# A change to a kernel

A Trainium2 kernel in raw Bass. Each change is traced through the code before it is run; then its result is given, and at the end why.

## The inputs

From the reference program:

~~~python
kernel_name = 'mk_gnn_preln_d2_gnn_r64_73597c'
_drawn_inputs = setup_inputs
def setup_inputs(seed: int=0):
    np.random.seed(seed)
    _w = jnp.asarray
    def _rec_inputs():
        import jax
        import jax.numpy as jnp
        _gk = jax.random.key(seed)
        x = -0.000202 + 1 * jax.random.normal(jax.random.fold_in(_gk, 1), (100000, 128), jnp.float32)
        src = jax.random.randint(jax.random.fold_in(_gk, 2), (50000,), 0, 100000, jnp.int32)
        dst = jax.random.randint(jax.random.fold_in(_gk, 3), (50000,), 0, 100000, jnp.int32)
        _o = jnp.argsort(dst, stable=True)
        src = src[_o]
        dst = dst[_o]
        edge_type_200 = jax.random.randint(jax.random.fold_in(_gk, 13), (50000,), 0, 200, jnp.int32)
        return (x, src, dst, edge_type_200)
    x, src, dst, edge_type_200 = _rec_inputs()
    def _L0_gnn_setup():
        import jax, jax.numpy as jnp
        import numpy as np
        N = 50000
        E = 500000
        R = 200
        DIN = 128
        DREL = 128
        DOUT = 128
        SLOPE = 0.01
        key = jax.random.key(seed)
        ks = jax.random.split(key, 6)
        x = jax.random.normal(ks[0], (N, DIN), dtype=jnp.float32)
        relation_embedding = jax.random.normal(ks[1], (R, DREL), dtype=jnp.float32)
        edge_index = jax.random.randint(ks[2], (2, E), 0, N, dtype=jnp.int32)
        edge_type = jax.random.randint(ks[3], (E,), 0, R, dtype=jnp.int32)
        W1 = jax.random.normal(ks[4], (2 * DIN + DREL, DOUT), dtype=jnp.float32) * 0.05
        b1 = jnp.zeros((DOUT,), dtype=jnp.float32)
        w2 = jax.random.normal(ks[5], (DOUT,), dtype=jnp.float32) * 0.05
        return {'x': x, 'relation_embedding': relation_embedding, 'W1': W1, 'b1': b1, 'w2': w2, 'edge_index': edge_index, 'edge_type': edge_type}
    _L0_gnn_all = _L0_gnn_setup()
    _L0_gnn_in = {k: v for k, v in _L0_gnn_all.items() if k in ('relation_embedding', 'W1', 'b1', 'w2')}
    del _L0_gnn_all
    def _L1_gnn_setup():
        import jax, jax.numpy as jnp
        import numpy as np
        N_NODES = 100000
        N_EDGES = 25000
        D_FEAT = 128
        key = jax.random.key(seed)
        k1, k2, k3 = jax.random.split(key, 3)
        feats = jax.random.normal(k1, (N_NODES, D_FEAT), dtype=jnp.float32)
        src = jax.random.randint(k2, (N_EDGES,), 0, N_NODES, dtype=jnp.int64)
        dst = jax.random.randint(k3, (N_EDGES,), 0, N_NODES, dtype=jnp.int64)
        return {'feats': feats, 'src': src, 'dst': dst}
    _L1_gnn_all = _L1_gnn_setup()
    _L1_gnn_in = {k: v for k, v in _L1_gnn_all.items() if k in ()}
    del _L1_gnn_all
    return {'x': x, 'src': src, 'dst': dst, 'edge_type_200': edge_type_200, 'L0_gnn_relation_embedding': _L0_gnn_in['relation_embedding'], 'L0_gnn_W1': _L0_gnn_in['W1'], 'L0_gnn_b1': _L0_gnn_in['b1'], 'L0_gnn_w2': _L0_gnn_in['w2']}
def setup_inputs(seed=0):
    import zlib
    import numpy as np
    out = dict(_drawn_inputs(seed))
    spreads = {'L0_gnn_b1': (0.0, 0.1)}
    factors = {'L0_gnn_w2': 6.054}
    for name, (base, spread) in spreads.items():
        noise = np.random.default_rng([zlib.crc32(name.encode()), seed]).standard_normal(out[name].shape)
        drawn = base * np.exp(spread * noise) if base else spread * noise
        out[name] = jnp.asarray(drawn.astype(out[name].dtype))
    for name, factor in factors.items():
        out[name] = (out[name] * factor).astype(out[name].dtype)
    return out
~~~

## The kernel

This version passes the check below. Parts that the changes do not touch are left out, as marked.

~~~python
import concourse.bass as bass
from concourse import mybir
from contextlib import ExitStack
P = 128
D = 128
GS = 16
BG = 4
NBLK = GS // BG
EPS = 1e-5
SLOPE = 0.01
FAR = float(2.0 ** 100)
SKIP = float(2 ** 20)
OFF = 200.0
def wait(engine, semaphore, value):
    if isinstance(value, int) and value <= 0:
        return
    engine.wait_ge(semaphore, value)
class Steps:
    def __init__(self, engine, semaphore, done):
        self.engine, self.semaphore, self.done = engine, semaphore, done
        self.n = 0
    def mark(self, instruction):
        self.n += 1
        instruction.then_inc(self.semaphore, 1)
    def settle(self):
        self.engine.wait_ge(self.semaphore, self.done + self.n)
    def then(self, instruction):
        self.mark(instruction)
        self.settle()
def general_path(nc, ctx, sem, buffers, x, src_e, dst_e, typ_e, out):
    f32, i32, u32 = mybir.dt.float32, mybir.dt.int32, mybir.dt.uint32
    ALU, ACT, AX = mybir.AluOpType, mybir.ActivationFunctionType, mybir.AxisListType.X
    ident, w1a, w1s, ub, relw, R, te_p, c_p, y_p, xe, ae, sel, rows, tiny = buffers
    N, T = x.shape[0], dst_e.shape[1] // P
    NP = -(-N // (GS * P)) * GS * P
    C = D + 1
    full, rest = N // P, N % P
    def table(name, n, m):
        return nc.dram_tensor(name, (n, m), f32, kind="Internal").ap()
    relw_d, c_d = table("relw_d", R, C), table("c_d", T * P, C)
    max_d, sum_d, agg_d, mid_d = table("max_d", NP, 1), table("sum_d", NP, C), table("agg_d", NP, C), table("mid_d", N, D)
    def flat(a, n):
        return a.rearrange("p a b -> p (a b)")[:, 0:n]
    w1b = flat(xe[:, 0, 0:2, :], C)
    cb, gathered, joined, ha = (flat(xe[:, 0, 2 * k:2 * k + 2, :], C) for k in (1, 2, 3, 4))
# ... lines 46 to 57 left out
        def __init__(self, dve, semaphore, turn, per):
            self.dve, self.semaphore, self.base, self.n = dve, semaphore, turn * per, 0
        def then(self, instruction):
            self.n += 1
            instruction.then_inc(self.semaphore, 1)
            self.dve.wait_ge(self.semaphore, self.base + self.n)
    class Roots:
        def __init__(self, name, per):
            self.per = per
            self.var, self.ln, self.root = sem(name + "_var"), sem(name + "_ln"), sem(name + "_root")
        def scalar_turn(self, act, t):
            for k in range(self.per):
                act.wait_ge(self.var, self.per * t + k + 1)
                nc.scalar.activation(log_var, tiny[:, 1, 5:6], ACT.Ln).then_inc(self.ln, 1)
                act.wait_ge(self.ln, self.per * t + k + 1)
                nc.scalar.activation(root0, log_var, ACT.Exp, scale=-0.5).then_inc(self.root, 1)
# ... lines 74 to 90 left out
    NORM = 9
    def tile_of(e, t):
        return e[:, bass.ds(t * P, P)].rearrange("o (p c) -> (o p) c", p=P)
    def rows_of(a, t, n=P):
        return a[bass.ds(t * P, n), :]
    def gather(into, a, at, n, moved):
        nc.gpsimd.indirect_dma_start(out=into, out_offset=None, in_=a,
                                     in_offset=bass.IndirectOffsetOnAxis(ap=at.bitcast(u32), axis=0),
                                     bounds_check=n, oob_is_err=False).then_inc(moved, 16)
    def scatter(a, at, from_, n, moved):
        nc.gpsimd.indirect_dma_start(out=a, out_offset=bass.IndirectOffsetOnAxis(ap=at.bitcast(u32), axis=0), in_=from_,
                                     in_offset=None, bounds_check=n, oob_is_err=False).then_inc(moved, 16)
# ... lines 103 to 105 left out
        def _(dve):
            v.memset(zeros, 0.0)
            v.memset(ones_row, -FAR)
            v.memset(cb, 0.0)
            v.memset(gathered, 0.0)
            v.memset(ha, 1.0)
            for k in range(2):
                v.memset(ae[:, k, :, :], 0.0)
            v.memset(rows[:, 0, :], 0.0)
            v.tensor_copy(w1b[:, 0:D], w1s[:, 1, :])
            v.tensor_copy(w1b[:, D:C], ub[:, :]).then_inc(ready, 1)
        @block.sync
        def _(sp):
            sp.wait_ge(ready, 1)
            sp.dma_start(relw_d[0:P, :], relw[:, 0, :]).then_inc(started, 16)
            sp.dma_start(relw_d[P:R, :], relw[0:R - P, 1, :]).then_inc(started, 16)
            with nc.sync.Fori(0, NP // (GS * P)) as t:
                sp.dma_start(max_d[bass.ds(t * GS * P, GS * P), :].rearrange("(p c) o -> p (c o)", p=P), ones_row[:, 0:GS]
                             ).then_inc(started, 16)
                for half in range(GS):
                    for a in (sum_d, agg_d):
                        sp.dma_start(a[bass.ds(t * GS * P + half * P, P), :], zeros[:, 0:C]).then_inc(started, 16)
            sp.wait_ge(started, 32 + NP // (GS * P) * 16 * (1 + 2 * GS))
    with nc.Block() as block:
        walk, inner, moved = sem("g_messages"), sem("g_messages_dve"), sem("g_messages_moved")
        K, KD = 151, 2 * NORM + 8
        roots = Roots("g_messages", 2)
        @block.sync
        def _(sp):
            sp.sem_inc(walk, 1)
            with nc.sync.Fori(0, T) as t:
                sp.wait_ge(walk, K * t + 1)
                for i, e in ((src_i, src_e), (dst_i, dst_e), (typ_i, typ_e)):
                    sp.dma_start(i, tile_of(e, t)).then_inc(walk, 16)
                sp.wait_ge(walk, K * t + 120)
                sp.dma_start(rows_of(c_d, t), cb).then_inc(walk, 16)
            sp.wait_ge(walk, K * T + 1)
# ... lines 143 to 160 left out
        def _(dve):
            with nc.vector.Fori(0, T) as t:
# ... lines 163 to 174 left out
                chain.then(v.tensor_scalar(other, cb[:, D:C], SLOPE, None, ALU.mult))
                v.tensor_tensor(cb[:, D:C], cb[:, D:C], other, ALU.max).then_inc(walk, 1)
                dve.wait_ge(walk, K * t + 119)
                chain.then(v.tensor_tensor(masked, c_p[:, 1, 0:P], mask, ALU.add))
# ... lines 179 to 183 left out
        def _(pe):
            with nc.tensor.Fori(0, T) as t:
                pe.wait_ge(walk, K * t + 114)
                nc.tensor.transpose(te_p[:, 0, 0:P], h_src, ident[:, :])
                nc.tensor.transpose(te_p[:, 0, P:2 * P], h_dst, ident[:, :])
                nc.tensor.transpose(c_p[:, 0, 0:P], dst_f.to_broadcast([P, P]), ident[:, :]).then_inc(walk, 1)
                pe.wait_ge(walk, K * t + 116)
                nc.tensor.matmul(y_p[:, 0, 0:C], hT[:, 0:P], w1a[:, :], start=True, stop=False)
                nc.tensor.matmul(y_p[:, 0, 0:C], hT[:, P:2 * P], w1b, start=False, stop=True).then_inc(walk, 1)
                pe.wait_ge(walk, K * t + 118)
                nc.tensor.transpose(c_p[:, 1, 0:P], cb[:, D:C].to_broadcast([P, P]), ident[:, :]).then_inc(walk, 1)
        @block.scalar
        def _(act):
            nc.scalar.preload_act_table_set("natural_log_exp_and_others")
            with nc.scalar.Fori(0, T) as t:
                roots.scalar_turn(act, t)
    with nc.Block() as block:
        walk, inner, moved = sem("g_sums"), sem("g_sums_dve"), sem("g_sums_moved")
        KS, KSD = 86, 5
        @block.sync
        def _(sp):
            sp.sem_inc(walk, 1)
            with nc.sync.Fori(0, T) as t:
                sp.wait_ge(walk, KS * t + 1)
                sp.dma_start(dst_i, tile_of(dst_e, t)).then_inc(walk, 16)
                sp.dma_start(cb, rows_of(c_d, t)).then_inc(walk, 16)
            sp.wait_ge(walk, KS * T + 1)
# ... lines 211 to 226 left out
        def _(dve):
            with nc.vector.Fori(0, T) as t:
# ... lines 229 to 237 left out
                dve.wait_ge(walk, KS * t + 70)
                chain.then(v.tensor_tensor(joined, y_p[:, 0, 0:C], gathered, ALU.add))
                assert chain.n == KSD, chain.n
                v.memset(other, 0.0).then_inc(walk, 1)
        @block.scalar
        def _(act):
            nc.scalar.preload_act_table_set("natural_log_exp_and_others")
            with nc.scalar.Fori(0, T) as t:
                act.wait_ge(walk, KS * t + 66)
                nc.scalar.activation(weight, shift, ACT.Exp).then_inc(walk, 1)
        @block.tensor
        def _(pe):
            with nc.tensor.Fori(0, T) as t:
                pe.wait_ge(walk, KS * t + 67)
                nc.tensor.transpose(c_p[:, 0, 0:P], dst_f.to_broadcast([P, P]), ident[:, :]).then_inc(walk, 1)
                pe.wait_ge(walk, KS * t + 69)
                nc.tensor.matmul(y_p[:, 0, 0:C], same, cb, start=True, stop=True).then_inc(walk, 1)
    def dense(name, a, sums, to, per, roots, arithmetic):
        walk, inner = sem(name), sem(name + "_dve")
        with nc.Block() as block:
            @block.sync
            def _(sp):
                def tile(t, n):
                    sp.wait_ge(walk, 49 * t + 1)
                    sp.dma_start(x_src[0:n, :], rows_of(a, t, n)).then_inc(walk, 16)
                    sp.dma_start(gathered[0:n, :], rows_of(sums, t, n)).then_inc(walk, 16)
                    sp.wait_ge(walk, 49 * t + 34)
                    sp.dma_start(rows_of(to, t, n), x_dst[0:n, :]).then_inc(walk, 16)
                sp.sem_inc(walk, 1)
                with nc.sync.Fori(0, full) as t:
                    tile(t, P)
                if rest:
                    tile(full, rest)
                sp.wait_ge(walk, 49 * (full + (rest > 0)) + 1)
            @block.vector
            def _(dve):
                def tile(t):
                    dve.wait_ge(walk, 49 * t + 33)
                    chain = Chain(dve, inner, t, per)
                    arithmetic(chain, roots, t)
                    assert chain.n == per, chain.n
                    v.memset(shift, 0.0).then_inc(walk, 1)
                with nc.vector.Fori(0, full) as t:
                    tile(t)
                if rest:
                    tile(full)
            @block.scalar
            def _(act):
                if roots is None:
                    return
                nc.scalar.preload_act_table_set("natural_log_exp_and_others")
                with nc.scalar.Fori(0, full) as t:
                    roots.scalar_turn(act, t)
                if rest:
                    roots.scalar_turn(act, full)
    def first_layer(chain, roots, t):
        chain.then(v.tensor_scalar(other, gathered[:, D:C], 0.5, None, ALU.max))
        chain.then(v.reciprocal(inverse, other))
        chain.then(v.tensor_scalar(h_src, gathered[:, 0:D], inverse, None, ALU.mult))
        chain.then(v.scalar_tensor_tensor(h_dst, h_src, SLOPE, h_src, ALU.mult, ALU.max))
        chain.then(v.tensor_tensor(x_dst, x_src, h_dst, ALU.add))
    dense("g_first", x, sum_d, mid_d, 5, None, first_layer)
    with nc.Block() as block:
        walk, inner, moved = sem("g_agg"), sem("g_agg_dve"), sem("g_agg_moved")
        KG, KGD = 85, NORM + 3
        roots = Roots("g_agg", 1)
        @block.sync
        def _(sp):
            sp.sem_inc(walk, 1)
            with nc.sync.Fori(0, T) as t:
                sp.wait_ge(walk, KG * t + 1)
                sp.dma_start(src_i, tile_of(src_e, t)).then_inc(walk, 16)
                sp.dma_start(dst_i, tile_of(dst_e, t)).then_inc(walk, 16)
            sp.wait_ge(walk, KG * T + 1)
        @block.gpsimd
        def _(pool):
            last_row = nc.gpsimd.to_reg(N - 1)
            with nc.gpsimd.Fori(0, T) as t:
                pool.wait_ge(walk, KG * t + 33)
                pool.sem_inc(turned, 1)
                gather(x_src, mid_d, src_i, last_row, moved)
                gather(gathered, agg_d, dst_i, last_row, moved)
                pool.wait_ge(moved, 48 * t + 32)
                pool.sem_inc(walk, 32)
# ... lines 322 to 327 left out
        def _(dve):
            with nc.vector.Fori(0, T) as t:
# ... lines 330 to 337 left out
                dve.wait_ge(walk, KG * t + 69)
                chain.then(v.tensor_tensor(joined, y_p[:, 0, 0:C], gathered, ALU.add))
                assert chain.n == KGD, chain.n
                v.memset(shift, 0.0).then_inc(walk, 1)
        @block.tensor
        def _(pe):
            with nc.tensor.Fori(0, T) as t:
                pe.wait_ge(walk, KG * t + 66)
                nc.tensor.transpose(c_p[:, 0, 0:P], dst_f.to_broadcast([P, P]), ident[:, :]).then_inc(walk, 1)
                pe.wait_ge(walk, KG * t + 68)
                nc.tensor.matmul(y_p[:, 0, 0:C], same, ha, start=True, stop=True).then_inc(walk, 1)
        @block.scalar
        def _(act):
            nc.scalar.preload_act_table_set("natural_log_exp_and_others")
            with nc.scalar.Fori(0, T) as t:
                roots.scalar_turn(act, t)
    def second_layer(chain, roots, t):
        norm_relu(chain, h_src, x_src, roots, t, 0)
        chain.then(v.tensor_scalar(other, gathered[:, D:C], 0.5, None, ALU.is_lt))
        chain.then(v.scalar_tensor_tensor(h_dst, h_src, other, gathered[:, 0:D], ALU.mult, ALU.add))
        chain.then(v.tensor_tensor(x_dst, x_src, h_dst, ALU.add))
    dense("g_second", mid_d, agg_d, out, NORM + 3, Roots("g_second", 1), second_layer)
UN = 3
UE = 2
NODES = UN * P
SLOTS = UE * P
QU = 4
XS = 13
XPRE = 5
HALF = 196
NIN = 6
XE = 16
CR = 32
TB = 2
LB = 8
SB_ = 8
LAG = 15
FOREIGN = 400.0
UG = 8
SPANS = ((0, 2), (1, 3), (3, 3), (5, 3), (6, 4), (8, 3), (10, 3), (12, 3), (14, 2))
UT = 5
TT = len(SPANS)
PG = 2 * UG
LB2 = 3
XE2 = 8
XS2 = 14
FIRST = (4, 2)
T_COUNT, T_CHAIN, T_WINDOW, T_APART = 60, 118, 150, 11
class Ring:
    def __init__(self, sem, name, slots, quantum):
        self.sems = [sem(f"{name}{s}") for s in range(slots)]
        self.slots, self.quantum = slots, quantum
    def of(self, n):
        return self.sems[n % self.slots]
    def count(self, n):
        return self.quantum * (n // self.slots + 1)
def gnn_two_layers(nc, x, src_e, dst_e, typ_e, rel, w1, b1, w2, out):
    f32, bf16, i32, u32 = mybir.dt.float32, mybir.dt.bfloat16, mybir.dt.int32, mybir.dt.uint32
    ALU, ACT, AX = mybir.AluOpType, mybir.ActivationFunctionType, mybir.AxisListType.X
    N = x.shape[0]
    W = dst_e.shape[1]
    EC = W // P
    R = rel.shape[0]
    RB = R - P
    RA = P - RB
    RC = 3 * RB - P
    C = D + 1
    NU = -(-N // NODES)
    NQ = -(-NU // QU)
    TC = 3
    TU = -(-NU // TC)
    assert TU * TC == NU and TU <= P and EC == 2 * HALF
    REST = N - (NU - 1) * NODES
    GROUPS = -(-N // P)
    NU2 = -(-GROUPS // UG)
    NP2 = NU2 // 2
    NG2 = NU2 * UG
    assert NU2 <= P and NG2 - 2 == GROUPS and NG2 - 2 == UN * NU - 1
    assert NU - (NQ - 1) * QU == 1 and P < REST < 2 * P
    tab_d = nc.dram_tensor("tab_d", (W, 3), f32, kind="Internal").ap()
    borders_d = nc.dram_tensor("borders_d", (NG2 + PG, 1), f32, kind="Internal").ap()
    scan_d = nc.dram_tensor("scan_d", (NU * UE, 4 * P), f32, kind="Internal").ap()
    place_d = nc.dram_tensor("place_d", (NU, SLOTS), bf16, kind="Internal").ap()
    types_d = nc.dram_tensor("types_d", (NU, SLOTS), bf16, kind="Internal").ap()
    x1_d = nc.dram_tensor("x1_d", (N, D), f32, kind="Internal").ap()
    ctx = ExitStack()
    with ctx:
        def sb(name, shape, dt):
            return ctx.enter_context(nc.sbuf_tensor(name, shape, dt))
        def pb(name, shape, dt):
            return ctx.enter_context(nc.psum_tensor(name, shape, dt))
        def sem(name):
            return ctx.enter_context(nc.semaphore(name))
# ... lines 431 to 456 left out
        pl2, skip2, idf2 = (spare2[0:NP2, k * P:(k + 1) * P] for k in range(3))
        idx_t = sb("idx_t", [P, UE * NU], u32)
        plc_t = sb("plc_t", [P, UE * NU], f32)
        none_t = sb("none_t", [P, UN * NU], f32)
        xn = sb("xn", [P, XS, QU * UN, D], f32)
        xe = sb("xe", [P, XE, UE, D], f32)
        an = sb("an", [P, 2, UN, D], f32)
        ae = sb("ae", [P, 2, UE, D], f32)
# ... lines 465 to 478 left out
        LC = max(LB * (UN + UE), LB2 * (UG + UT + 1))
# ... lines 480 to 507 left out
        x_in = Ring(sem, "x_in", XS2, 32)
        gathered = Ring(sem, "gathered", XE, 16 * UE)
        scratch = xn[:, :, :, :].rearrange("p a b c -> p (a b c)")
        taken = [0]
        def part(n, start=None):
            if start is not None:
                taken[0] = start
            at = taken[0]
            taken[0] += n
            assert taken[0] <= XS * QU * UN * D
            return scratch[:, at:at + n]
        def parts_of(a, q):
            at = q * QU * NODES
            if q < NQ - 1:
                half = QU * UN // 2
                return [(a[at + h * half * P:at + (h + 1) * half * P, :].rearrange("(g p) d -> p g d", p=P),
                         h * half, (h + 1) * half, P) for h in range(2)]
            return [(a[at:at + P, :].rearrange("(g p) d -> p g d", p=P), 0, 1, P),
                    (a[at + P:N, :].rearrange("(g p) d -> p g d", p=REST - P), 1, 2, REST - P)]
        def parts2_of(a, q):
            at = q * UG * P
            if q < NU2 - 1:
                half = UG // 2
                return [(a[at + h * half * P:at + (h + 1) * half * P, :].rearrange("(g p) d -> p g d", p=P),
                         h * half, (h + 1) * half, P) for h in range(2)]
            full = (N - at) // P
            return [(a[at:at + full * P, :].rearrange("(g p) d -> p g d", p=P), 0, full, P),
                    (a[at + full * P:N, :].rearrange("(g p) d -> p g d", p=N - at - full * P), full, full + 1, N - at - full * P)]
# ... lines 536 to 560 left out
        def half(a, e):
            return a[:, :, e * P:(e + 1) * P]
        first_p = s_p[0:TU, 0:2 * P]
        flag_p = s_p[0:1, 2 * P:2 * P + 1]
        def first_sync(sp):
            def first_x(q):
                for rows_, g0, g1, np_ in parts_of(x, q):
                    sp.dma_start(xn[0:np_, q, g0:g1, :], rows_).then_inc(x_in.of(q), 16)
            for to, from_, landed in ((dsti, dst_e, k_dst), (srci, src_e, k_edge), (typi, typ_e, k_edge)):
                sp.dma_start(to, from_.rearrange("o (p c) -> (o p) c", p=P)).then_inc(landed, 16)
# ... lines 571 to 588 left out
        def first_gpsimd(pool):
# ... lines 590 to 617 left out
            for e in range(UE):
                pool.wait_ge(k_idxc, e + 1)
                for u in range(FIRST[e]):
                    j = e * TU + u
                    g.indirect_dma_start(out=xe[:, u, e, :], out_offset=None, in_=x,
                                         in_offset=bass.IndirectOffsetOnAxis(ap=idx_t[:, j:j + 1], axis=0),
                                         bounds_check=last_row, oob_is_err=False).then_inc(gathered.of(u), 16)
        def first_tensor(pe):
            pe.wait_ge(k_const, 1)
# ... lines 627 to 647 left out
        def first_vector(dve):
# ... lines 649 to 659 left out
            steps.then(v.tensor_reduce(cnt1, less1, AX, ALU.add))
            steps.then(v.tensor_scalar(r1, cnt1, 1.0, 0.0, ALU.subtract, ALU.max))
            steps.then(v.tensor_scalar(r2, r1, float(HALF), None, ALU.mult))
            v.tensor_copy(row_at, r2).then_inc(k_row, 1)
# ... lines 664 to 670 left out
            def dot_w2(into, a, n):
                steps.then(v.tensor_tensor_reduce(out=junk[0:n, 0:D], in0=a, in1=w2b[0:n, :], scale=1.0, scalar=0.0,
                                                  op0=ALU.mult, op1=ALU.add, accum_out=into))
# ... lines 674 to 700 left out
            def rows_of(e):
                p, f = pl[:, :, e, 0:P], fo[:, :, e, 0:P]
                v.scalar_tensor_tensor(half(idf, e), f, SKIP, gwin[:, :, e, 0:P, 1], ALU.mult, ALU.add).then_inc(k_idx, 1)
                steps.then(v.scalar_tensor_tensor(half(far, e), f, SKIP, p, ALU.mult, ALU.add))
                v.tensor_scalar(half(pq, e), half(far, e), FOREIGN, None, ALU.min).then_inc(k_plc, 1)
            def tables_of(e):
                dve.wait_ge(k_plc, e + 1)
                v.tensor_copy(half(plb, e), half(pq, e)).then_inc(k_places, 1)
                v.tensor_copy(half(tyb, e), gwin[:, :, e, 0:P, 2]).then_inc(k_types, 1)
# ... lines 710 to 741 left out
        with ExitStack() as ctx2:
            class Layer:
                def __init__(self, n):
                    self.n = n
                    self.ahead = 3 - n
                    self.dve = sem(f"dve_{n}")
                    self.var = sem(f"var_{n}")
                    self.ln = sem(f"ln_{n}")
                    self.rstd0 = sem(f"rstd0_{n}")
                    self.rstd = sem(f"rstd_{n}")
                    self.nrm = sem(f"nrm_{n}")
                    self.sel = sem(f"sel_{n}")
                    self.y = sem(f"y_{n}")
                    self.x1 = sem(f"x1_{n}")
# ... lines 756 to 761 left out
            s_b, s_bT, s_d, s_w, s_sB, s_wT, s_al, s_soft = (sem(name) for name in ("b", "bT", "d", "w", "sB", "wT", "al", "soft"))
            def cut(sizes, most, total=NU):
                at, found = 0, []
                while at < total:
                    n = min(sizes[len(found)] if len(found) < len(sizes) else most, total - at)
                    found.append((at, at + n))
                    at += n
                return found
            def by_unit(batches):
                return {u: j for j, (lo, hi) in enumerate(batches) for u in range(lo, hi)}
            LNB, SMB = cut((2, 2, 4, 4) + 30 * (LB,) + (4, 2, 2, 1), LB), cut((), SB_)
            LN_OF, SM_OF = by_unit(LNB), by_unit(SMB)
            LNB2 = cut((1, 1, 2) + 28 * (LB2,) + (2, 2, 2, 1, 1, 1, 1), LB2, NU2)
            LN2_OF = by_unit(LNB2)
            SM_END = {hi - 1: k for k, (lo, hi) in enumerate(SMB)}
            PAIRS = -(-NU // 2)
            def statistics_steps(batches, ahead):
                units, ends = {}, {}
                done = None
                for j, (lo, hi) in enumerate(batches):
                    end = lo - ahead - (1 if hi == NU2 else 2)
                    if done is None:
                        done = end - (hi - lo)
                    for i, u in enumerate(range(lo, hi)):
                        units.setdefault(min(done + 1 + i * (end - done) // (hi - lo), end), []).append(u)
                    ends[end] = j
                    done = end
                return units, ends
# ... lines 790 to 793 left out
            def column(u, e):
                return (UE * (u // TU) + e) * TU + u % TU
            def xs_of(u):
                return xn[:, u // QU % XS, u % QU * UN:(u % QU + 1) * UN, :]
            def xe_of(u):
                return xe[:, u % XE, :, :]
            def valid(u):
                return 0 <= u < NU
            xgroups = xn[:, :, :, :].rearrange("p a b d -> p (a b) d")
            etiles = xe[:, :, :, :].rearrange("p a b d -> p (a b) d")
            def xs2_of(u):
                at = QU * UN + UG * (u % XS2)
                return xgroups[:, at:at + UG, :]
            def xe2_of(u):
                k = u % XE2
                return etiles[:, UT * k:UT * (k + 1), :] if k < 6 else xgroups[:, UT * (k - 6):UT * (k - 5), :]
            def groups2(u):
                return UG if u < NU2 - 1 else UG - 2
            def tiles2(u):
                return UT - u % 2 if u < NU2 - 1 else TT - UT - 1
            def span_of(u, k):
                first, n = SPANS[k]
                lo, hi = u % 2 * UG, u % 2 * UG + groups2(u)
                return max(first, lo), min(first + n, hi)
            def pieces2(u):
                at, found = 0, []
                for k in range(u % 2 * (UT - 1), u % 2 * UT + tiles2(u)):
                    lo, hi = span_of(u, k)
                    found.append((k, lo, hi, at))
                    at += (hi - lo) * P
                return found
            def landed2(u):
                first_layer = 16 * UE * len(range(u % XE2, NU, XE))
                return first_layer + 16 * ((UT - u % 2) * (u // XE2) + tiles2(u))
            def valid2(u):
                return 0 <= u < NU2
            block = ctx2.enter_context(nc.Block())
            @block.sync
            def _(sp):
                first_sync(sp)
                def load_x(q):
                    if q >= XS:
                        sp.wait_ge(stored.of(q - XS), stored.count(q - XS))
                    for rows_, g0, g1, np_ in parts_of(x, q):
                        sp.dma_start(xn[0:np_, q % XS, g0:g1, :], rows_).then_inc(x_in.of(q), 16)
                def load_x2(q):
                    at, per = UG * P * q, QU * NODES
                    for n in range(at // per, (min(at + UG * P, N) - 1) // per + 1):
                        sp.wait_ge(stored.of(n), stored.count(n))
                    if q < XS2:
                        for n in range(NQ - XS + UG * q // (QU * UN), NQ - XS + (UG * q + UG - 1) // (QU * UN) + 1):
                            sp.wait_ge(stored.of(n), stored.count(n))
                    else:
                        sp.wait_ge(stored.of(NQ + q - XS2), stored.count(NQ + q - XS2))
                    for rows_, g0, g1, np_ in parts2_of(x1_d, q):
                        sp.dma_start(xs2_of(q)[0:np_, g0:g1, :], rows_).then_inc(x_in.of(NQ + q), 16)
                def load_tables(q):
                    wait(sp, s_selT, QU // 2 * (q - TB + 1))
                    wait(sp, s_oh, q - TB + 1)
                    lo, hi = QU * q, min(QU * (q + 1), NU)
                    sp.sem_inc(turns, 1)
                    for to, table in ((plr, place_d), (tyr, types_d)):
                        sp.dma_start(to[:, q % TB, 0:(hi - lo) * SLOTS],
                                     table[lo:hi, :].rearrange("g s -> (g s)").partition_broadcast(P)
                                     ).then_inc(tables_in.of(q), 16)
                def load_scan(k):
                    lo, hi = SMB[k]
                    wait(sp, s_al, k - 1)
                    sp.dma_start(scn[0:UE * (hi - lo), k % 2, :, :].rearrange("g a b -> g (a b)"), scan_d[UE * lo:UE * hi, :]).then_inc(scn_in.of(k), 16)
                def store(q):
                    for i, (rows_, g0, g1, np_) in enumerate(parts_of(x1_d, q)):
                        sp.wait_ge(L1.x1, min(QU // 2 * q + i + 1, PAIRS))
                        sp.dma_start(rows_, xn[0:np_, q % XS, g0:g1, :]).then_inc(stored.of(q), 16)
                def store2(q):
                    sp.wait_ge(L2.x1, q + 1)
                    for rows_, g0, g1, np_ in parts2_of(out, q):
                        sp.dma_start(rows_, xs2_of(q)[0:np_, g0:g1, :]).then_inc(stored.of(NQ + q), 16)
                def load_ends2():
                    by = borders_d.rearrange("(r j) o -> r (j o)", j=PG)
                    last = NP2 - 1
                    sp.dma_start(ends2[0:last, 0:PG], by[0:last, :]).then_inc(k_moved2, 16)
                    sp.dma_start(ends2[0:last, PG:PG + 1], by[1:NP2, 0:1], allow_slow_non_contiguous=True).then_inc(k_moved2, 16)
                    sp.dma_start(ends2[last:NP2, 0:PG - 1], by[last:NP2, 0:PG - 1]).then_inc(k_moved2, 16)
                    for c in (PG - 1, PG):
                        sp.dma_start(ends2[last:NP2, c:c + 1], by[last:NP2, PG - 2:PG - 1]).then_inc(k_moved2, 16)
# ... lines 879 to 895 left out
                for t in range(NQ + behind):
# ... lines 897 to 900 left out
                    elif t + XPRE - NQ < early:
                        load_x2(t + XPRE - NQ)
                    if t % 2 == 0 and 2 <= t // 2 < len(SMB):
                        load_scan(t // 2)
                    if t >= behind:
                        store(t - behind)
                    if t == T_COUNT // QU - 8:
                        sp.dma_start(places1, place_d.rearrange("(k p) s -> p k s", p=TU)).then_inc(k_moved2, 16)
                    if t == T_COUNT // QU + 6:
                        sp.wait_ge(k_borders, 1)
                        sp.dma_start(borders_d[0:UN * NU, :].rearrange("(k p i) o -> p k (i o)", p=TU, i=UN), borders[:, :, :]
                                     ).then_inc(k_moved2, 16)
                    if t == T_COUNT // QU + 10:
                        sp.wait_ge(k_moved2, 32)
                        load_ends2()
                behind = 2
                for t in range(NU2 + behind):
                    if t + early < NU2:
                        load_x2(t + early)
                    if t >= behind:
                        store2(t - behind)
                for n in range(NQ + NU2 - XS2, NQ + NU2):
                    sp.wait_ge(stored.of(n), stored.count(n))
            @block.gpsimd
            def _(pool):
                first_gpsimd(pool)
                last_row = nc.gpsimd.to_reg(N - 1)
                def gather(u):
                    if u == TU:
                        pool.wait_ge(k_idxc, 3)
                    wait(pool, L1.nrm, u - XE + 1)
                    pool.sem_inc(turns, 1)
                    for e in range(UE):
                        if u < FIRST[e]:
                            continue
                        j = column(u, e)
                        nc.gpsimd.indirect_dma_start(out=xe_of(u)[:, e, :], out_offset=None, in_=x,
                                                     in_offset=bass.IndirectOffsetOnAxis(ap=idx_t[:, j:j + 1], axis=0),
                                                     bounds_check=last_row, oob_is_err=False
                                                     ).then_inc(gathered.of(u), 16)
                def gather2(u):
                    wait(pool, L2.nrm, u - XE2 + 1)
                    pool.sem_inc(turns, 1)
                    for k in range(tiles2(u)):
                        j = NP2 * (u % 2 * UT + k) + u // 2
                        nc.gpsimd.indirect_dma_start(out=xe2_of(u)[:, k, :], out_offset=None, in_=x1_d,
                                                     in_offset=bass.IndirectOffsetOnAxis(ap=idx2[:, j:j + 1], axis=0),
                                                     bounds_check=last_row, oob_is_err=False
                                                     ).then_inc(gathered.sems[u % XE2], 16)
                def window2(k):
                    if k == 0:
                        pool.wait_ge(k_borders, 2)
                    else:
                        pool.wait_ge(k_rows2, k)
                    nc.gpsimd.indirect_dma_start(out=win2.rearrange("p c t -> p (c t)"), out_offset=None, in_=tab_d,
                                                 in_offset=bass.IndirectOffsetOnAxis(ap=at2[:, k:k + 1].bitcast(u32), axis=0)
                                                 ).then_inc(k_win2, 16)
                for u in range(NU):
                    k, at = divmod(u - T_WINDOW - 6, T_APART)
                    if at == 0 and 0 <= k < TT:
                        window2(k)
                    gather(u)
                pool.wait_ge(s_c, NU)
                nc.gpsimd.iota(row2, pattern=[[1, 4 * P]], base=0, channel_multiplier=0, allow_small_or_imprecise_dtypes=True
                               ).then_inc(k_row2, 1)
                for n in range(NQ - XS, NQ):
                    pool.wait_ge(stored.of(n), stored.count(n))
                pool.wait_ge(L1.nrm, NU)
                pool.wait_ge(k_tables2, TT)
                for u in range(NU2):
                    gather2(u)
            spare = cs[:, :, :, :].rearrange("p a b c -> p (a b c)")
            WIDE = sum(n for g, n in SPANS) * P // 2
            own2_ = spare[:, 0:3 * UG * D].rearrange("p (u g d) -> p u g d", u=3, d=D)
            edge2 = spare[:, 3 * UG * D:3 * (UG + UT) * D].rearrange("p (u e d) -> p u e d", u=3, d=D)
            sel2 = spare[:, 3 * (UG + UT) * D:3 * (UG + UT) * D + 2 * WIDE].rearrange("p (u s) -> p u s", u=2)
            sums2 = [y_p, c_p, t_p]
            @block.vector
            def _(dve):
                first_vector(dve)
                v = nc.vector
                def rel_parts():
                    for c, n, to in ((0, P, [relk[:, i, :] for i in range(3)]),
                                     (1, RB, [relk[0:RB, 3, :], relx[0:RB, 0, :], relx[0:RB, 1, :]])):
                        sm.then(v.tensor_copy(to[0], relw[0:n, c, :]))
                        sm.then(v.tensor_tensor(junk[0:n, :], relw[0:n, c, :], to[0], ALU.subtract))
                        sm.then(v.tensor_copy(to[1], junk[0:n, :]))
                        last = v.tensor_tensor(to[2], junk[0:n, :], to[1], ALU.subtract)
                        if c == 0:
                            sm.then(last)
                    last.then_inc(k_relx, 1)
                def scan_masks():
                    q = pq.rearrange("p k (e c) -> p (k e) c", c=P)
                    v.memset(mt[:, :, 2, 0:1], 0.0)
                    v.memset(mt[:, :, 3, P - 1:P], 0.0)
                    v.tensor_tensor(mt[:, :, 2, 1:P], q[:, :, 1:P], q[:, :, 0:P - 1], ALU.is_equal)
                    sm.then(v.tensor_tensor(mt[:, :, 3, 0:P - 1], q[:, :, 0:P - 1], q[:, :, 1:P], ALU.is_equal))
                    v.tensor_scalar(mt[:, :, 0:2, :], mt[:, :, 2:4, :], 1.0, FAR, ALU.subtract, ALU.mult).then_inc(k_scan, 1)
                def stats(s):
                    for u in L1.units_at.get(s, ()):
                        j = LN_OF[u]
                        n = u // QU
                        if u % QU == 0:
                            dve.wait_ge(x_in.of(n), x_in.count(n))
                        dve.wait_ge(gathered.of(u), gathered.count(u))
                        at = u - LNB[j][0]
                        if at % 2 == 0:
                            two_rows(j, UN * at, xn[:, n % XS, u % QU * UN:u % QU * UN + 2, :])
                        else:
                            two_rows(j, UN * at - 1, xn[:, n % XS, u % QU * UN - 1:u % QU * UN + 1, :])
                            two_rows(j, UN * at + 1, xn[:, n % XS, u % QU * UN + 1:u % QU * UN + 3, :])
                        if at % 2 == 0 and u == NU - 1:
                            two_rows(j, UN * at + 2, xn[:, n % XS, u % QU * UN + 2:u % QU * UN + 4, :])
                        last = two_rows(j, LB * UN + UE * at, xe_of(u))
                        if u == LNB[j][1] - 1:
                            ln.mark(last)
                def stats2(s):
                    for u in L2.units_at.get(s, ()):
                        j = LN2_OF[u]
                        at = u - LNB2[j][0]
                        dve.wait_ge(x_in.of(NQ + u), x_in.count(NQ + u))
                        for g in range(0, groups2(u), 2):
                            two_rows(j, UG * at + g, xs2_of(u)[:, g:g + 2, :])
                        dve.wait_ge(gathered.sems[u % XE2], landed2(u))
                        c = LB2 * UG + (UT + 1) * at
                        for e in (0, 2):
                            last = two_rows(j, c + e, xe2_of(u)[:, e:e + 2, :])
                        if u % 2 == 0:
                            last = two_rows(j, c + UT - 1, xe2_of(u)[:, 0:UT:UT - 1, :])
                        if u == LNB2[j][1] - 1:
                            ln.mark(last)
                def two_rows(j, c, rows_):
                    return v.bn_stats(st[:, j % 2, c:c + 2, :].rearrange("p c t -> p (c t)"), rows_.rearrange("p r d -> p d r"))
                def variances(L, s):
                    j = L.batch_end.get(s)
                    if j is None:
                        return
                    ln.settle()
                    wait(dve, L.rstd, j)
                    v.tensor_scalar(var[:, :], st[:, j % 2, :, 2], 1.0 / D, EPS, ALU.mult, ALU.add).then_inc(L.var, 1)
                def ln_piece(L, s, piece):
                    j = L.batch_end.get(s - 1)
                    if j is None:
                        return
                    t0, t1 = (tiny[:, c, :] for c in range(2))
                    r = rstd[:, j % 2, :]
                    lo, hi = L.batches[j]
                    if piece == 0:
                        dve.wait_ge(L.rstd0, j + 1)
                        ln.mark(v.tensor_tensor(t0, var[:, :], rstd0[:, :], ALU.mult))
                    if piece == 1:
                        ln.settle()
                        ln.mark(v.scalar_tensor_tensor(t1, t0, -0.5, rstd0[:, :], ALU.mult, ALU.mult))
                    if piece == 2:
# ... lines 1055 to 1057 left out
                        ln.mark(v.scalar_tensor_tensor(r, t1, 1.5, rstd0[:, :], ALU.add, ALU.mult))
                    if piece == 3 and L is L2:
                        ln.settle()
                        k = min(UG * hi, UN * NU) - UG * lo
                        ln.mark(v.tensor_tensor(r[:, 0:k], r[:, 0:k], none_t[:, UG * lo:UG * lo + k], ALU.mult))
                    if piece == 4:
# ... lines 1064 to 1066 left out
                def softmax_piece(s, piece):
# ... lines 1068 to 1074 left out
                    if piece == 0:
                        dve.wait_ge(s_cs, hi)
                        wait(dve, s_bT, k)
                        b = cs[:, lo % CR:lo % CR + hi - lo, :, D]
                        v.scalar_tensor_tensor(sc[:, 0:n].rearrange("p (u e) -> p u e", e=UE), b, SLOPE, b, ALU.mult, ALU.max).then_inc(s_b, 1)
                    if piece == 1:
                        dve.wait_ge(scn_in.of(k), scn_in.count(k))
                        dve.wait_ge(s_bT, k + 1)
                        sm.mark(v.tensor_tensor_scan(mF[0:n, :], reset[:, 0, :], s_p[0:n, 0:P], -FAR, ALU.add, ALU.max))
                    if piece == 2:
                        sm.settle()
                        sm.mark(v.tensor_tensor_scan(mB[0:n, ::-1], reset[:, 1, ::-1], mF[0:n, ::-1], -FAR, ALU.add, ALU.max))
                    if piece == 3:
                        sm.settle()
# ... lines 1089 to 1093 left out
                    if piece == 5:
                        sm.settle()
                        wait(dve, s_wT, k)
                        v.tensor_tensor_scan(sB[0:n, ::-1], reset[:, 3, ::-1], sF[0:n, ::-1], 0.0, ALU.mult, ALU.max).then_inc(s_sB, 1)
                    if piece == 6:
                        dve.wait_ge(s_wT, k + 1)
# ... lines 1100 to 1102 left out
                def places(i):
                    if not 0 <= i < PAIRS:
                        return
                    q, n = 2 * i // QU, min(2, NU - 2 * i)
                    if 2 * i % QU == 0:
                        dve.wait_ge(tables_in.of(q), tables_in.count(q))
                    wait(dve, s_turn, 2 * i - 2)
                    at = 2 * i % QU * SLOTS
# ... lines 1111 to 1115 left out
                def kinds(q):
                    if not 0 <= q < NQ:
                        return
                    dve.wait_ge(tables_in.of(q), tables_in.count(q))
                    wait(dve, s_c, QU * (q - 1))
                    n = min(QU, NU - QU * q) * SLOTS
                    for i in range(3):
                        last = v.tensor_scalar(ot[:, q % 2, i, 0:n], tyr[:, q % TB, 0:n], kcol[:, i:i + 1], None, ALU.is_equal)
                    last.then_inc(s_oh, 1)
# ... lines 1125 to 1137 left out
                def select2(u):
                    if not valid2(u):
                        return
                    wait(dve, L2.y, u - 1)
                    for k, lo, hi, at in pieces2(u):
                        j, n, skip = NP2 * k + u // 2, (hi - lo) * P, (lo - SPANS[k][0]) * P
                        last = v.tensor_scalar(sel2[:, u % 2, at:at + n], row2[:, skip:skip + n], plc2[:, j:j + 1], None, ALU.is_equal)
                    last.then_inc(L2.sel, 1)
# ... lines 1146 to 1218 left out
                def pair_of(i):
                    n = min(2, NU - 2 * i)
                    at = 2 * i % QU * UN
                    return n, xn[:, 2 * i // QU % XS, at:at + n * UN, :]
                def slope1(i):
                    if not 0 <= i < PAIRS:
                        return
                    n, xs = pair_of(i)
                    dve.wait_ge(s_lr, 2 * i + n)
                    at = 2 * i % 4
                    y = lr[:, at:at + n, :, :].rearrange("p u i c -> p (u i) c")[:, :, 0:D]
                    v.scalar_tensor_tensor(y, y, SLOPE, y, ALU.mult, ALU.max).then_inc(s_own, 1)
                def add1(i):
                    if not 0 <= i < PAIRS:
                        return
                    n, xs = pair_of(i)
                    at = 2 * i % 4
                    y = lr[:, at:at + n, :, :].rearrange("p u i c -> p (u i) c")
                    v.tensor_scalar(none_t[:, 2 * UN * i:2 * UN * i + UN * n], y[:, :, D + 1], 0.5, None, ALU.is_lt)
                    dve.wait_ge(s_own, i + 1)
                    v.tensor_tensor(xs, xs, y[:, :, 0:D], ALU.add).then_inc(L1.x1, 1)
                def add2(u):
                    if not valid2(u):
                        return
                    n = groups2(u)
                    dve.wait_ge(L2.y, u + 1)
                    xs = xs2_of(u)[:, 0:n, :].rearrange("p g d -> p (g d)")
                    v.tensor_tensor(xs, xs, sums2[u % 3][:, :, :].rearrange("p b f -> p (b f)")[:, 0:n * D], ALU.add).then_inc(L2.x1, 1)
# ... lines 1247 to 1290 left out
                def roots(L, j):
                    act.wait_ge(L.var, j + 1)
                    a(lnv[:, :], var[:, :], ACT.Ln).then_inc(L.ln, 1)
                    act.wait_ge(L.ln, j + 1)
                    a(rstd0[:, :], lnv[:, :], ACT.Exp, scale=-0.5).then_inc(L.rstd0, 1)
# ... lines 1296 to 1327 left out
                def turned(u):
                    if not valid(u):
                        return
                    act.wait_ge(s_turn, u + 1)
                    wait(act, s_c, u - 1)
                    a(th[:, u % 2, :], t_p[:, u % 2, :], ACT.Copy).then_inc(s_ev, 1)
                def messages(u):
                    if not valid(u):
                        return
                    act.wait_ge(s_c, u + 1)
                    wait(act, L1.y, u - CR + 1)
                    a(cs[:, u % CR, :, 0:C], c_p[:, u % 2, 0:UE * C].rearrange("p (e c) -> p e c", c=C), ACT.Copy).then_inc(s_cs, 1)
                def slopes(u):
                    if not valid(u):
                        return
                    act.wait_ge(L1.y, u + 1)
                    wait(act, L1.x1, (u - 4) // 2 + 1)
                    a(lr[:, u % 4, :, :].rearrange("p i c -> p (i c)"), y_p[:, u % 2, 0:UN * (D + 2)], ACT.Copy).then_inc(s_lr, 1)
                def exponentials(k):
                    n = UE * (SMB[k][1] - SMB[k][0])
                    act.wait_ge(s_d, k + 1)
                    wait(act, s_wT, k)
                    a(soft[0:n, 3, :], soft[0:n, 2, :], ACT.Exp).then_inc(s_w, 1)
# ... lines 1351 to 1428 left out
                def rows_to_tables2(k):
                    pe.wait_ge(k_rows2, k + 1)
                    tr(b_p[:, 0:NP2], pl2, ident[0:NP2, 0:NP2])
                    tr(b_p[:, P:P + NP2], idf2, ident[0:NP2, 0:NP2]).then_inc(k_rows2T, 1)
                def flag2_sum():
                    pe.wait_ge(k_borders, 3)
                    mm(b_p[0:1, 2 * P:2 * P + 1], wrong2[:, TT:TT + 1], ones[0:NP2, :], start=True, stop=True).then_inc(k_flag2, 1)
                def scores_to_rows(k):
                    n = UE * (SMB[k][1] - SMB[k][0])
                    pe.wait_ge(s_b, k + 1)
                    wait(pe, s_d, k)
                    tr(s_p[0:n, 0:P], sc[:, 0:n], ident[:, :]).then_inc(s_bT, 1)
                def weights_to_columns(k):
                    n = UE * (SMB[k][1] - SMB[k][0])
                    pe.wait_ge(s_sB, k + 1)
                    wait(pe, s_al, k)
                    for c, a in enumerate((soft[:, 3, :], soft[:, 5, :])):
                        last = tr(s_p[:, P + n * c:P + n * (c + 1)], a[0:n, :], ident[0:n, 0:n])
                    last.then_inc(s_wT, 1)
# ... lines 1448 to 1466 left out
                def _(sp):
                    sp.wait_ge(k_ready, 1)
                @block.gpsimd
                def _(pool):
                    pool.wait_ge(k_ready, 1)
                @block.vector
                def _(dve):
                    dve.wait_ge(k_ready, 1)
                @block.scalar
                def _(act):
                    act.wait_ge(k_ready, 1)
                @block.tensor
                def _(pe):
                    pe.wait_ge(k_ready, 1)
        with nc.Else(), ExitStack() as ctx3:
            general_path(nc, ctx3, sem, general_buffers, x, src_e, dst_e, typ_e, out)
def kernel(x, src, dst, edge_type_200, L0_gnn_relation_embedding, L0_gnn_W1, L0_gnn_b1, L0_gnn_w2):
# ... lines 1484 to 1489 left out
    def padded(a, end):
        return np.concatenate([a, np.full(width - n_edges, end, a.dtype)]).reshape(1, width)
# ... lines 1492 to 1494 left out
    args = [nc.dram_tensor(f"in_{k}", a.shape, mybir.dt.from_np(a.dtype), kind="ExternalInput").ap() for k, a in arrays.items()]
    out = nc.dram_tensor("out", x.shape, mybir.dt.float32, kind="ExternalOutput").ap()
# ... lines 1497 to 1500 left out
~~~

## The check

Each version is built for the chip and then run in the instruction-level simulator with its race detector on. The run must end, and the outputs must be finite and agree with the reference within bounds. A version can fail by a data race, a semaphore race, a deadlock, NaN or inf, wrong values, a read of memory that it has not written, or a refusal by the build. The simulator fills memory that was never written with NaN and refuses most reads of bytes that still belong to an earlier tile.

## Change 1, to the kernel above

~~~diff
--- before.py
+++ after.py
@@ -822,9 +822,14 @@
                     found.append((k, lo, hi, at))
                     at += (hi - lo) * P
                 return found
-            def landed2(u):
-                first_layer = 16 * UE * len(range(u % XE2, NU, XE))
-                return first_layer + 16 * ((UT - u % 2) * (u // XE2) + tiles2(u))
+            HEAD = 2
+            def sem2(u, part_):
+                return gathered.sems[2 * (u % XE2) + part_]
+            def landed2(u, part_):
+                first_layer = 16 * UE * len(range(2 * (u % XE2) + part_, NU, XE))
+                if part_ == 0:
+                    return first_layer + 16 * HEAD * (u // XE2 + 1)
+                return first_layer + 16 * ((3 - u % 2) * (u // XE2) + tiles2(u) - HEAD)
             def valid2(u):
                 return 0 <= u < NU2
             block = ctx2.enter_context(nc.Block())
@@ -930,6 +935,8 @@
                         pool.wait_ge(k_idxc, 3)
                     wait(pool, L1.nrm, u - XE + 1)
                     pool.sem_inc(turns, 1)
+                    if u >= 2:
+                        pool.wait_ge(gathered.of(u - 2), gathered.count(u - 2))
                     for e in range(UE):
                         if u < FIRST[e]:
                             continue
@@ -942,11 +949,13 @@
                     wait(pool, L2.nrm, u - XE2 + 1)
                     pool.sem_inc(turns, 1)
                     for k in range(tiles2(u)):
+                        if u and k in (0, HEAD):
+                            pool.wait_ge(sem2(u - 1, k // HEAD), landed2(u - 1, k // HEAD))
                         j = NP2 * (u % 2 * UT + k) + u // 2
                         nc.gpsimd.indirect_dma_start(out=xe2_of(u)[:, k, :], out_offset=None, in_=x1_d,
                                                      in_offset=bass.IndirectOffsetOnAxis(ap=idx2[:, j:j + 1], axis=0),
                                                      bounds_check=last_row, oob_is_err=False
-                                                     ).then_inc(gathered.sems[u % XE2], 16)
+                                                     ).then_inc(sem2(u, int(k >= HEAD)), 16)
                 def window2(k):
                     if k == 0:
                         pool.wait_ge(k_borders, 2)
@@ -1021,7 +1030,8 @@
                         dve.wait_ge(x_in.of(NQ + u), x_in.count(NQ + u))
                         for g in range(0, groups2(u), 2):
                             two_rows(j, UG * at + g, xs2_of(u)[:, g:g + 2, :])
-                        dve.wait_ge(gathered.sems[u % XE2], landed2(u))
+                        for part_ in range(2):
+                            dve.wait_ge(sem2(u, part_), landed2(u, part_))
                         c = LB2 * UG + (UT + 1) * at
                         for e in (0, 2):
                             last = two_rows(j, c + e, xe2_of(u)[:, e:e + 2, :])
~~~

### Trace

1. The diff, hunk by hunk.
 - Hunk 1: `landed2(u)` becomes `landed2(u, part_)`. `HEAD = 2` and `sem2(u, part_)` are new, indexing `gathered.sems[2 * (u % XE2) + part_]`.
 - Hunk 2: in `gather(u)`, Pool waits on `gathered.of(u - 2)` from u = 2, after `sem_inc(turns, 1)`.
 - Hunk 3: in `gather2(u)`, Pool waits on `sem2(u - 1, k // HEAD)` at k = 0 and k = 2.
 - Hunk 3 too: the increments of `gather2` go to `sem2(u, int(k >= HEAD))`.
 - Hunk 4: `stats2` waits on two semaphores instead of one. No buffer, bank, shape or operand changes.

2. Constants. N = 100000 and NODES = 384 give NU = 261, TU = 87, NQ = 66. GROUPS = 782, NU2 = 98, NP2 = 49. XE = 16 semaphores with quantum 32, and XE2 = 8. The largest index in `sem2` is 2*7+1 = 15, so it stays inside `gathered.sems`. Every (u % 8, part) pair has its own semaphore.

3. First-layer totals. `gathered.of(u)` is semaphore u % 16, and each unit adds 16*UE = 32. Semaphore s ends at 32 * len(range(s, 261, 16)). For s = 0 to 4 that is 17 units, 544. For s = 5 to 15 it is 16 units, 512. The new `first_layer` uses s = 2*(u % 8)+part_, the same index as `sem2`, so the base agrees with the semaphore in every case.

4. Part 0 counts. `tiles2(u)` is 5 for even u, 4 for odd u below 97, and TT-UT-1 = 3 for u = 97. k = 0 and 1 always exist, so each unit adds 32. u = 0: 544+32 = 576 on semaphore 0. u = 8: 608. u = 97: semaphore 2, 97//8 = 12, 544+32*13 = 960. These equal the increments issued.

5. Part 1 counts. Even u issues k = 2, 3, 4, three DMAs; odd u issues k = 2, 3, two; u = 97 issues k = 2 only. A slot u % 8 holds one parity, so `3 - u % 2` describes all its earlier users. u = 0: semaphore 1, 544+48 = 592. u = 8: 544+16*(3+3) = 640. u = 97: semaphore 3, 544+16*(2*12+1) = 944, against 12 units of 32 plus one 16 = 400 above 544. Equal. No wait asks for more than is issued, and none asks for less than all of its part.

6. Does the new wait in `gather` ask for something not yet issued? At u = 2 it is semaphore 0 at 32. Both of unit 0's gathers come from `first_gpsimd`, since FIRST = (4, 2) covers u = 0 for e = 0 and e = 1. At u = 3, semaphore 1 is likewise covered. At u = 4, semaphore 2 needs 32: e = 0 from `first_gpsimd` and e = 1 from `gather(2)`. At u = 6, unit 4 was issued wholly by `gather(4)`. At u = 18, unit 16 gives count 64 on semaphore 0; at u = 260, unit 258 gives 32*17 = 544 on semaphore 2. All lie earlier on the same Pool queue, and DMA engines wait on no semaphore themselves, as the Trainium skill states under DMA: Bandwidth & Descriptors. So no cycle is possible here.

7. Could the wait be met by other increments? Semaphore (u-2) % 16 is next incremented by unit u+14, which Pool issues later. Unit u-18's increments are already needed for the target. The target is the full sum of everything issued, so a partial sum from two DMAs in flight cannot meet it. That fits the skill's warning that only the full count shows that data landed.

8. The handover between the layers. Semaphores 8 to 15 now serve layer two, which they did not before. Pool itself waits only up to unit 258, so are the increments of units 259 and 260 (semaphores 3 and 4) ordered before `gather2`? `pool.wait_ge(L1.nrm, NU)` stands before `gather2(0)`. `stats` makes Vector wait for `gathered.of(u)` for each unit. The lines that raise `L1.nrm` are left out (`norm`); that same count already gates reuse of the `xe` slot in `gather`. The base of 544 or 512 is therefore complete at `gather2(0)`, and the first-layer Vector waits lie behind it.

9. `gather2` waits. u = 0 has none. At u = 1, k = 0, Pool waits for semaphore 0 at 576, issued at u = 0. At k = 2, `2 // HEAD` = 1, so semaphore 1 at 592, also issued. At u = 50: `sem2(49, 0)` is semaphore 2 at 544+32*7 = 768, and `sem2(49, 1)` is semaphore 3 at 544+16*(2*6+2) = 768. At u = 97: unit 96, semaphores 0 and 1, at 544+32*13 = 960 and 544+16*39 = 1168. k = 2 exists for every unit, so both waits are reached. No wait needs Vector or Scalar progress, so the old `L2.nrm` gate remains the only outside dependence.

10. `stats2`. Vector now waits for both parts before the first `two_rows` on `xe2_of(u)`, which reads all five tiles for even u. Tiles 0 and 1 are covered by part 0, the rest by part 1. For odd u the loop e = 0, 2 reads tiles 0 to 3. For u = 97 it reads tile 3, which this layer's unit 97 does not gather. Slot 1 holds unit 89's tile 3 there, an older value whose read is unchanged by the diff; its writer is ordered by the part 1 target, which includes unit 89's two tail DMAs.

11. Can a re-increment overtake a waiting Vector? Unit u+8 reuses `sem2(u, ·)` only behind `wait(pool, L2.nrm, u + 1)`. The raise of `L2.nrm` is in left-out lines (`norm2`), but it is the gate that protects the same slot's bytes. Both new Vector waits stand before the `bn_stats` reads of that unit's `xe2_of(u)`, so they lie on the same chain as the old wait. Pool's own waits on these semaphores precede its later increments on the same queue.

12. Position relative to `sem_inc(turns, 1)`. The new waits come after it, directly before the indirect DMA. `window2` and `first_gpsimd` have a wait directly before an indirect DMA too. The `L1.nrm` and `L2.nrm` waits still precede it all, so the slot protection is not weakened. The names `sem2` and `landed2` are defined before `nc.Block()` and used inside closures; both printed callers of `landed2` pass two arguments.

13. Weighing. The change only lowers the number of gathers in flight and splits the completion counts. The riskiest new access is the layer-two use of semaphores 8 to 15 and of 3 and 4 after units 259 and 260; `pool.wait_ge(L1.nrm, NU)` closes it. Counts match at u = 0, 8 and 97, and no wait points forward. The forecast is a pass, with the left-out `norm` and `norm2` as the remaining doubt.

Verdict before the run: it passes the check (chance of passing: 90 in 100).

### Result

The version passed the check.

## Why change 1 passed

A near version failed with a semaphore race:

~~~text
SemaphoreRace: Pool (I-1745) waits for semaphore $165 gathered4 >= 16, which can be met by Pool (I-1738) (incremented it to 16) and also by Pool (I-1739) (incremented it to 32): on hardware the wait may pass after either.
~~~

From that version to this one (the hunks that bear on the fault; one other is left out):

~~~diff
--- before.py
+++ after.py
@@ -824,7 +823,12 @@
                     at += (hi - lo) * P
                 return found
-            def landed2(u):
-                first_layer = 16 * UE * len(range(u % XE2, NU, XE))
-                return first_layer + 16 * ((UT - u % 2) * (u // XE2) + tiles2(u))
+            HEAD = 2
+            def sem2(u, part_):
+                return gathered.sems[2 * (u % XE2) + part_]
+            def landed2(u, part_):
+                first_layer = 16 * UE * len(range(2 * (u % XE2) + part_, NU, XE))
+                if part_ == 0:
+                    return first_layer + 16 * HEAD * (u // XE2 + 1)
+                return first_layer + 16 * ((3 - u % 2) * (u // XE2) + tiles2(u) - HEAD)
             def valid2(u):
                 return 0 <= u < NU2
@@ -932,10 +936,9 @@
                     wait(pool, L1.nrm, u - XE + 1)
                     pool.sem_inc(turns, 1)
+                    if u >= 2:
+                        pool.wait_ge(gathered.of(u - 2), gathered.count(u - 2))
                     for e in range(UE):
                         if u < FIRST[e]:
                             continue
-                        v, at = divmod(UE * u + e - FLIGHT, UE)
-                        if v >= max(FIRST):
-                            pool.wait_ge(gathered.of(v), gathered.count(v) - 16 * (UE - 1 - at))
                         j = column(u, e)
                         nc.gpsimd.indirect_dma_start(out=xe_of(u)[:, e, :], out_offset=None, in_=x,
@@ -943,21 +946,15 @@
                                                      bounds_check=last_row, oob_is_err=False
                                                      ).then_inc(gathered.of(u), 16)
-                order2 = [(u, k) for u in range(NU2) for k in range(tiles2(u))]
-                place2 = {tile: n for n, tile in enumerate(order2)}
-                def in_flight2(u, k):
-                    n = place2[u, k] - FLIGHT
-                    if n >= 0:
-                        v, at = order2[n]
-                        pool.wait_ge(gathered.sems[v % XE2], landed2(v) - 16 * (tiles2(v) - 1 - at))
                 def gather2(u):
                     wait(pool, L2.nrm, u - XE2 + 1)
                     pool.sem_inc(turns, 1)
                     for k in range(tiles2(u)):
-                        in_flight2(u, k)
+                        if u and k in (0, HEAD):
+                            pool.wait_ge(sem2(u - 1, k // HEAD), landed2(u - 1, k // HEAD))
                         j = NP2 * (u % 2 * UT + k) + u // 2
                         nc.gpsimd.indirect_dma_start(out=xe2_of(u)[:, k, :], out_offset=None, in_=x1_d,
                                                      in_offset=bass.IndirectOffsetOnAxis(ap=idx2[:, j:j + 1], axis=0),
                                                      bounds_check=last_row, oob_is_err=False
-                                                     ).then_inc(gathered.sems[u % XE2], 16)
+                                                     ).then_inc(sem2(u, int(k >= HEAD)), 16)
                 def window2(k):
                     if k == 0:
@@ -1034,5 +1031,6 @@
                         for g in range(0, groups2(u), 2):
                             two_rows(j, UG * at + g, xs2_of(u)[:, g:g + 2, :])
-                        dve.wait_ge(gathered.sems[u % XE2], landed2(u))
+                        for part_ in range(2):
+                            dve.wait_ge(sem2(u, part_), landed2(u, part_))
                         c = LB2 * UG + (UT + 1) * at
                         for e in (0, 2):
~~~

The easiest place to break is a Pool wait on a count that several gathers in flight can build up. `gather(u)` now waits with `pool.wait_ge(gathered.of(u - 2), gathered.count(u - 2))`. The target is the sum of everything issued on that semaphore so far: at u = 6 it is 32 on `gathered4`, which needs both of unit 4's DMAs. The next user, unit 20, is issued later.

The near version waited for `gathered.count(v) - 16 * (UE - 1 - at)`. For v = 4 and at = 0 that gives 16, while unit 4's two gathers share the semaphore; the value of `FLIGHT`, which sets the u and e of that wait, is not printed. The message's "gathered4 >= 16" matches this. Pool (I-1738) and (I-1739) are likely those two gathers.

`in_flight2` repeated the pattern with `landed2(v) - 16 * (tiles2(v) - 1 - at)`. Here `sem2` gives the head and the tail of each slot `u % XE2` its own semaphore, and each wait asks for the whole running total on it, 576 and 592 for unit 0.

The rule comes from the message, a wait that different increments can meet. The Trainium skill's page on DMA agrees: gathers in flight sharing a semaphore can mix their counts. Neither version was run on a chip (not run).

The trace in hindsight. The forecast was right. Step 7 decided it: the target is the full sum of everything issued on that semaphore. Steps 4, 5 and 9 did the counting for the second layer; 960 and 944 for unit 97, and 960 and 1168 for unit 96, recount correctly. Steps 8 and 11 rest on the left-out raises of `L1.nrm` and `L2.nrm`. The pass settles, for the simulator, the doubt about units 259 and 260 before semaphores 3 and 4 are used again, and that about reuse after eight units.

To carry over. When a change throttles gathers by waiting on their completion semaphore, check that each gather on that semaphore which the wait does not count is ordered after the wait or after the gathers it counts; otherwise a partial count can be met by either of two in flight.
